# A change to a kernel

A Trainium2 kernel in raw Bass. Each change is traced through the code before it is run; then its result is given, and at the end why.

## The inputs

From the reference program:

~~~python
kernel_name = 'mk_xattn_ffn_d4_seqx_r8_81bec6'
~~~

The reference program's inputs, by name, type and shape:

~~~text
x: float32 [32, 128, 128]
ctx_1024: float32 [32, 128, 128]
fside_Bx16_0: float32 [32, 16]
mask_BxS2_if0: int32 [32, 128]
L0_xattn_w_q: float32 [128, 128]
L0_xattn_b_q: float32 [128]
L0_xattn_w_k: float32 [128, 128]
L0_xattn_b_k: float32 [128]
L0_xattn_w_v: float32 [128, 128]
L0_xattn_b_v: float32 [128]
L0_xattn_w_out: float32 [128, 128]
L0_xattn_b_out: float32 [128]
L0_ffn_w_freq_real: float32 [128, 128]
L0_ffn_w_freq_imag: float32 [128, 128]
L0_ffn_bias: float32 [128]
L1_xattn_Wk: float32 [128, 128]
L1_xattn_bk: float32 [128]
L1_xattn_Wv: float32 [128, 128]
L1_xattn_bv: float32 [128]
L1_xattn_Wq: float32 [128, 128]
L1_xattn_bq: float32 [128]
L1_xattn_Woff: float32 [80, 128]
L1_xattn_boff: float32 [80]
L1_xattn_Wo: float32 [128, 128]
L1_xattn_bo: float32 [128]
L1_ffn_gate_w: float32 [8, 128]
L1_ffn_w_up: float32 [8, 384, 128]
L1_ffn_w_down: float32 [8, 128, 192]
L1_ffn_sg_gate: float32 [192, 128]
L1_ffn_sg_up: float32 [192, 128]
L1_ffn_sg_down: float32 [128, 192]
L2_xattn_ln1_w: float32 [128]
L2_xattn_ln1_b: float32 [128]
L2_xattn_ln2_w: float32 [128]
L2_xattn_ln2_b: float32 [128]
L2_xattn_Wq: float32 [128, 1024]
L2_xattn_Wkv: float32 [128, 2048]
L2_xattn_Wout: float32 [1024, 128]
L2_ffn_router_w: float32 [128, 8]
L2_ffn_router_b: float32 [8]
L2_ffn_w1: float32 [8, 128, 1024]
L2_ffn_w2: float32 [8, 512, 128]
L3_xattn_Wq: float32 [128, 128]
L3_xattn_bq: float32 [128]
L3_xattn_Wk: float32 [128, 128]
L3_xattn_bk: float32 [128]
L3_ffn_gate_w: float32 [64, 128]
L3_ffn_gate_bias: float32 [64]
L3_ffn_Wg: float32 [64, 88, 128]
L3_ffn_Wu: float32 [64, 88, 128]
L3_ffn_Wd: float32 [64, 128, 88]
L3_ffn_Sg: float32 [176, 128]
L3_ffn_Su: float32 [176, 128]
L3_ffn_Sd: float32 [128, 176]
~~~

## The kernel

This version passes the check below. Parts that the changes do not touch are left out, as marked.

~~~python
from contextlib import ExitStack
import numpy as np
import concourse.bass as bass
from concourse import mybir
F32 = mybir.dt.float32
BF16 = mybir.dt.bfloat16
I32 = mybir.dt.int32
U16 = mybir.dt.uint16
U32 = mybir.dt.uint32
ALU = mybir.AluOpType
ACT = mybir.ActivationFunctionType
X = mybir.AxisListType.X
ds = bass.ds
P = 128
B = 32
GB = 4
G = B // GB
GT = GB * P
# ... lines 19 to 21 left out
H = 16
class Counter:
    def __init__(self, sem, per, earlier=0):
        self.sem, self.per, self.credit = sem, per, per + 1 + earlier
# ... lines 26 to 59 left out
    def take(self, n, dt=F32):
        words = n if dt == F32 else (n + 1) // 2
        assert self.used + words <= self.words, (self.used, words, self.words)
        at = self.words - self.used - words if self.from_end else self.used
        v = self.tensor[:, at:at + words]
        self.used += words
        return v if dt == F32 else v.bitcast(dt)
# ... lines 67 to 71 left out
        self.bank = [self.psum[:, i * 512:(i + 1) * 512] for i in range(8)]
# ... lines 73 to 97 left out
def layernorm(core, src, start, dst_natural=None, dst_t=None, t_scale=None, t_bias=None, keep=None):
# ... lines 99 to 164 left out
    def act(a):
        with a.Fori(0, G) as g:
            for half in range(2):
                a.wait_ge(turned.sem, turned.at(g, half + 1))
                out = dst_t[:, ds(g * GT + half * 2 * P, 2 * P)]
                if t_scale is None:
                    ins = nc.scalar.activation(out, core.bank[half][:, 0:2 * P], ACT.Copy)
# ... lines 172 to 178 left out
def stage_attention0(core, arena, start):
    nc, d, bank = core.nc, core.dram, core.bank
    DH, QUADS = P // H, H // GB
    SCALE = 1.0 / DH ** 0.5
# ... lines 183 to 186 left out
    qT, kT = arena.take(GT), arena.take(GT)
    qm = [arena.take(H * P) for _ in range(GB)]
    cT = arena.take(GB * P)
    vaug = arena.take(GB * H * (DH + 1)).rearrange("p (b h e) -> p b h e", b=GB, h=H)
# ... lines 191 to 193 left out
    pT = [arena.take(GT) for _ in range(2)]
    rsum = arena.take(2 * H)
    ao, aoT = arena.take(2 * P), arena.take(2 * P)
# ... lines 197 to 224 left out
    def pool(p):
        nc.gpsimd.memset(vaug[:, :, :, DH:DH + 1], 1.0).then_inc(ones_set, 1)
# ... lines 227 to 230 left out
        def prepare(g, b):
# ... lines 232 to 239 left out
            nc.gpsimd.tensor_tensor(
                qm[b % GB][:, half * P:].rearrange("p (h q) -> p h q", h=half),
                qT[:, b % GB * P:(b % GB + 1) * P].unsqueeze(1).to_broadcast([P, half, P]),
# ... lines 243 to 247 left out
    def dve(v):
        fns["dve"](v)
        v.wait_ge(ones_set, 3)
        def mask_q(g, b):
# ... lines 252 to 254 left out
            nc.vector.tensor_tensor(
                qm[b % GB][:, 0:half * P].rearrange("p (h q) -> p h q", h=half),
                qT[:, b % GB * P:(b % GB + 1) * P].unsqueeze(1).to_broadcast([P, half, P]),
# ... lines 258 to 270 left out
        def normalise(g, b, c):
            v.wait_ge(av.sem, av.at(g, (b + 1) * QUADS))
            o = bank[4 + b % 2][:, 0:H * (DH + 1)].rearrange("p (h e) -> p h e", h=H)
            r = rsum[:, b % 2 * H:b % 2 * H + H]
            c.link(nc.vector.reciprocal(r, o[:, :, DH]))
            v.wait_ge(aot.sem, aot.at(g, b - 1))
            nc.vector.tensor_tensor(ao[:, b % 2 * P:(b % 2 + 1) * P].rearrange("p (h e) -> p h e", h=H),
                                    o[:, :, 0:DH], r.unsqueeze(2).to_broadcast([P, H, DH]), ALU.mult) \
# ... lines 279 to 298 left out
    def pe(t):
# ... lines 300 to 302 left out
        def natural(g, b, quads=range(QUADS)):
# ... lines 304 to 307 left out
            for q in quads:
                t.wait_ge(mx.sem, mx.at(g, b * QUADS + q - 1))
                for i in range(4):
                    h = q * 4 + i
                    ins = nc.tensor.matmul(bank[q % 2][:, i * P:(i + 1) * P], qm[b % GB][:, h * P:(h + 1) * P],
                                           kT[:, b % GB * P:(b % GB + 1) * P], start=True, stop=True)
# ... lines 314 to 320 left out
        def attend(g, b):
            def av_quad(q):
# ... lines 323 to 326 left out
                for i in range(4):
                    h = q * 4 + i
                    ins = nc.tensor.matmul(bank[4 + b % 2][:, h * (DH + 1):(h + 1) * (DH + 1)],
                                           pT[q % 2][:, i * P:(i + 1) * P], vaug[:, b % GB, h, :], start=True, stop=True)
                ins.then_inc(av.sem, 1)
            t.wait_ge(nmc.sem, nmc.at(g, b + 1))
            for q in range(QUADS):
                n = b * QUADS + q
                t.wait_ge(ex.sem, ex.at(g, n - 1))
                nc.tensor.matmul(bank[2 + q % 2][:, :], kT[:, b % GB * P:(b % GB + 1) * P],
# ... lines 337 to 351 left out
        def turn_out(g, b):
            t.wait_ge(aon.sem, aon.at(g, b + 1))
            t.wait_ge(xd.sem, xd.at(g, b))
            nc.tensor.transpose(bank[6][:, 0:P], ao[:, b % 2 * P:(b % 2 + 1) * P], core.ident).then_inc(aot.sem, 1)
# ... lines 356 to 384 left out
    def act(a):
# ... lines 386 to 388 left out
        def copy_max(g, b):
            a.wait_ge(nmt.sem, nmt.at(g, b + 1))
            a.wait_ge(st.sem, st.at(g, (b - 1) * QUADS))
            nc.scalar.activation(nmT[b % 2], bank[7][:, 0:P // 2].bitcast(BF16), ACT.Copy).then_inc(nmc.sem, 1)
# ... lines 393 to 400 left out
        def copy_ao(g, b):
            a.wait_ge(aot.sem, aot.at(g, b + 1))
            a.wait_ge(yd.sem, yd.at(g, b - 1))
            nc.scalar.activation(aoT[:, b % 2 * P:(b % 2 + 1) * P], bank[6][:, 0:P], ACT.Copy).then_inc(aoc.sem, 1)
        def copy_qkv(g, b):
# ... lines 406 to 410 left out
            slot = slice(b % GB * P, (b % GB + 1) * P)
            nc.scalar.activation(qT[:, slot], bank[7][:, P:2 * P], ACT.Identity, bias=bqk[:, 0:1]).then_inc(qkv.sem, 1)
            nc.scalar.activation(kT[:, slot], bank[7][:, 2 * P:3 * P], ACT.Identity, bias=bqk[:, 1:2]) \
                .then_inc(qkv.sem, 1)
            nc.scalar.activation(vaug[:, b % GB, :, 0:DH], bank[7][:, 3 * P:4 * P].rearrange("p (h e) -> p h e", h=H),
                                 ACT.Copy).then_inc(qkv.sem, 1)
# ... lines 417 to 428 left out
def stage_fourier_ffn(core, arena, start):
    nc, d, bank = core.nc, core.dram, core.bank
# ... lines 431 to 435 left out
    xT = arena.take(GT)
# ... lines 437 to 444 left out
    def pool(p):
        fns["pool"](p)
        p.wait_ge(*ln_done)
        with p.Fori(0, G) as g:
            for half in range(2):
                p.wait_ge(yd.sem, yd.at(g, half - 1))
                nc.gpsimd.tensor_copy(xT[:, half * 2 * P:(half + 1) * 2 * P],
                                      xnT[:, ds(g * GT + half * 2 * P, 2 * P)]).then_inc(ct.sem, 1)
# ... lines 453 to 472 left out
    def act(a):
        fns["act"](a)
        a.wait_ge(pre, 1)
        nc.scalar.activation(ab, bank[4][:, 0:2 * P], ACT.Copy).then_inc(prec, 1)
        a.wait_ge(pre, 2)
        nc.scalar.activation(m, bank[5][:, 0:P], ACT.Copy, scale=1.0 / P).then_inc(prec, 1)
    def dve(v):
        fns["dve"](v)
        with v.Fori(0, G) as g:
            for half in range(2):
                v.wait_ge(yd.sem, yd.at(g, half + 1))
                xs = x[:, ds(g * GT + half * 2 * P, 2 * P)]
                nc.vector.tensor_tensor(xs, xs, bank[2 + half][:, 0:2 * P], ALU.add).then_inc(xd.sem, 1)
    return dict(load=load, pool=pool, dve=dve, pe=pe, act=act), [(xd.sem, xd.at(G, 0))]
def stage_attention1(core, arena, start):
    nc, d, bank = core.nc, core.dram, core.bank
    x, xnT, ctxT = core.x, core.xnT, core.ctxT
    NK, DH = 5, P // H
# ... lines 491 to 495 left out
    SCALE = 0.5 / DH ** 0.5
# ... lines 497 to 504 left out
    qpT, qn = arena.take(GT), arena.take(GT)
# ... lines 506 to 508 left out
    rows = arena.take(GB * 2 * P, BF16)
    rT = arena.take(GB * 2 * P, BF16)
    kvs = [arena.take(3 * GT, BF16) for _ in range(2)]
    kvr = arena.take(GT)
    oh = [arena.take(GT, BF16) for _ in range(4)]
    prod = arena.take(QC * 4 * 2 * DH)
    sp_, s2, sc, ee, pw, aw = (arena.take(n) for n in (2 * 2 * R, 2 * R, R, R, R, 2 * R))
    mxs, sm = arena.take(H), arena.take(H)
    gv = [arena.take(2 * R * DH) for _ in range(2)]
    pv = arena.take(2 * R * DH)
    cx, cxT = arena.take(P), arena.take(P)
    G2 = [core.psum[:, 3 * 512:3 * 512 + QC * 128], core.psum[:, 5 * 512:5 * 512 + QC * 128]]
    w_in, set_, pre = core.sem("a1_w_in"), core.sem("a1_set"), core.sem("a1_pre")
# ... lines 522 to 559 left out
    def pool(p):
        for sem, n in start:
            p.wait_ge(sem, n)
        nc.gpsimd.memset(ones, 1.0).then_inc(set_, 1)
        rv = rows.rearrange("p (c r) -> p c r", r=P)
        nc.gpsimd.memset(rv[:, :, 3 * HR:3 * HR + 2], 1.0).then_inc(set_, 1)
        nc.gpsimd.memset(rv[:, :, 3 * HR + 2:P], 0.0).then_inc(set_, 1)
        nc.gpsimd.memset(cT.rearrange("p (b c) -> p b c", c=CW)[:, :, P:CW], 0.0).then_inc(set_, 1)
        fns["pool"](p)
        def split_kv(g, b):
            p.wait_ge(kvd.sem, kvd.at(g, b + 1))
            k3 = kvs[b % 2].rearrange("p (s n) -> p s n", s=3)
            nc.gpsimd.tensor_tensor(k3[:, 1, :], kvr, ones[:, 0:1].to_broadcast([P, GT]), ALU.mult).then_inc(kvl.sem, 1)
            p.wait_ge(kvl.sem, kvl.at(g, 2 * b + 1))
            nc.gpsimd.tensor_tensor(k3[:, 2, :], kvr, k3[:, 1, :], ALU.subtract).then_inc(kvl.sem, 1)
        def weigh_values(g, b):
# ... lines 576 to 578 left out
            nc.gpsimd.tensor_tensor(pv.rearrange("p (r e) -> p r e", e=DH),
                                    gv[b % 2].rearrange("p (r e) -> p r e", e=DH),
                                    aw.unsqueeze(2).to_broadcast([P, 2 * R, DH]), ALU.mult).then_inc(vpd.sem, 1)
# ... lines 582 to 592 left out
    def pe(t):
        fns["pe"](t)
        t.wait_ge(w_in, 64)
        t.wait_ge(set_, 4)
# ... lines 597 to 621 left out
        def sample(g, n):
# ... lines 623 to 630 left out
            for j in range(4):
                r = m * 4 + j
                h = r // NK
                col = (r - c * QC * 4) * 4 * DH
                for s in range(3):
                    ins = nc.tensor.matmul(G2[c % 2][:, col:col + 4 * DH], oh[n % 4][:, j * P:(j + 1) * P],
                                           k5[:, s, :, :, h * DH:(h + 1) * DH], start=s == 0, stop=s == 2)
# ... lines 638 to 649 left out
        with t.Fori(0, G) as g:
            t.wait_ge(rla.sem, rla.at(g, 0))
            t.wait_ge(rlv.sem, rlv.at(g, 0))
            nc.tensor.matmul(bank[0], wq, xnT[:, ds(g * GT, GT)], start=True, stop=True).then_inc(pj.sem, 1)
# ... lines 654 to 665 left out
            for c in range(2 * GB):
                ins = nc.tensor.transpose(bank[0].bitcast(BF16)[:, c * P:(c + 1) * P], rows[:, c * P:(c + 1) * P],
# ... lines 668 to 689 left out
    def act(a):
        fns["act"](a)
        a.wait_ge(w_in, 64)
        def high_part(g, b):
            a.wait_ge(kvp.sem, kvp.at(g, b + 1))
            a.wait_ge(gat.sem, gat.at(g, (b - 1) * QUADS))
            nc.scalar.activation(kvs[b % 2][:, 0:GT], bank[2] if b == 0 else bank[7], ACT.Copy).then_inc(kvh.sem, 1)
# ... lines 697 to 700 left out
        def copy_values(g, b, c):
# ... lines 702 to 704 left out
            nc.scalar.activation(gv[b % 2].rearrange("p (c r e) -> p c r e", c=CH, e=DH)[:, c],
                                 G2[c % 2].rearrange("p (r e) -> p r e", r=n)[:, :, DH:2 * DH], ACT.Copy) \
# ... lines 707 to 710 left out
        def copy_ctx(g, b):
            a.wait_ge(cxt.sem, cxt.at(g, b + 1))
            a.wait_ge(yd.sem, yd.at(g, b))
            nc.scalar.activation(cxT, bank[7][:, 0:P], ACT.Copy).then_inc(cxc.sem, 1)
        with a.Fori(0, G) as g:
# ... lines 716 to 720 left out
            nc.scalar.activation(qn, bank[1], ACT.Copy).then_inc(pc.sem, 1)
            a.wait_ge(pj.sem, pj.at(g, 4))
            nc.scalar.activation(rT, bank[0].bitcast(BF16), ACT.Copy).then_inc(pc.sem, 1)
# ... lines 724 to 744 left out
    def dve(v):
        fns["dve"](v)
        v.wait_ge(w_in, 64)
        v.wait_ge(set_, 4)
# ... lines 749 to 755 left out
        def find_places(g, c):
# ... lines 757 to 776 left out
            rv = rows.rearrange("p (c r) -> p c r", r=P)
# ... lines 778 to 789 left out
        def rest_part(g, b):
            v.wait_ge(kvh.sem, kvh.at(g, b + 1))
            v.wait_ge(kvl.sem, kvl.at(g, 2 * b))
            nc.vector.tensor_tensor(kvr, bank[2] if b == 0 else bank[7], kvs[b % 2][:, 0:GT], ALU.subtract) \
# ... lines 794 to 797 left out
            nc.vector.tensor_scalar(oh[n % 4], bank[n % 3], 0.0, None, ALU.max).then_inc(rlv.sem, 1)
        def key_products(g, b, c, ch):
            v.wait_ge(gat.sem, gat.at(g, b * QUADS + (c + 1) * QC))
            v.wait_ge(pc.sem, pc.at(g, 2))
            g4 = G2[c % 2].rearrange("p (h r e) -> p h r e", h=4, e=2 * DH)[:, :, :, 0:DH]
            q4 = qn[:, b * P + c * 4 * DH:b * P + (c + 1) * 4 * DH].rearrange("p (h e) -> p h e", h=4)
            nc.vector.tensor_tensor(prod.rearrange("p (h r e) -> p h r e", h=4, e=DH), g4,
                                    q4.unsqueeze(2).to_broadcast([P, 4, 2 * NK, DH]), ALU.mult).then_inc(kp.sem, 1)
            v.wait_ge(kp.sem, kp.at(g, b * CH + c + 1))
            ch.link(nc.vector.tensor_reduce(sp_[:, b % 2 * 2 * R + c * 8 * NK:b % 2 * 2 * R + (c + 1) * 8 * NK],
                                            prod.rearrange("p (r e) -> p r e", e=DH), X, ALU.add))
        def scores(g, b, ch):
            ch.link(nc.vector.tensor_tensor(s2, sp_[:, b % 2 * 2 * R:(b % 2 + 1) * 2 * R],
                                            w01[:, b * 2 * R:(b + 1) * 2 * R], ALU.mult))
            ch.link(nc.vector.tensor_reduce(sc, s2.rearrange("p (r i) -> p r i", i=2), X, ALU.add))
            ch.link(nc.vector.tensor_reduce(mxs, sc.rearrange("p (h k) -> p h k", k=NK), X, ALU.max))
            s3 = sc.rearrange("p (h k) -> p h k", k=NK)
            nc.vector.tensor_tensor(s3, s3, mxs.unsqueeze(2).to_broadcast([P, H, NK]), ALU.subtract) \
                .then_inc(scd.sem, 1)
        def weights(g, b, ch):
            v.wait_ge(exd.sem, exd.at(g, b + 1))
            e3 = ee.rearrange("p (h k) -> p h k", k=NK)
            ch.link(nc.vector.tensor_reduce(sm, e3, X, ALU.add))
            ch.link(nc.vector.reciprocal(sm, sm))
            ch.link(nc.vector.tensor_tensor(pw.rearrange("p (h k) -> p h k", k=NK), e3,
                                            sm.unsqueeze(2).to_broadcast([P, H, NK]), ALU.mult))
            nc.vector.scalar_tensor_tensor(aw.rearrange("p (r i) -> p r i", i=2),
                                           w01[:, b * 2 * R:(b + 1) * 2 * R].rearrange("p (r i) -> p r i", i=2), 0.5,
                                           pw.unsqueeze(2).to_broadcast([P, R, 2]), ALU.mult, ALU.mult) \
                .then_inc(awd.sem, 1)
        def sum_values(g, b):
            v.wait_ge(vpd.sem, vpd.at(g, b + 1))
            v.wait_ge(cxt.sem, cxt.at(g, b))
            nc.vector.tensor_reduce(cx.rearrange("p (h e) -> p h e", h=H),
                                    pv.rearrange("p (h r e) -> p h e r", h=H, e=DH), X, ALU.add).then_inc(cxd.sem, 1)
        def update(g, b):
            v.wait_ge(yd.sem, yd.at(g, b + 1))
            xs = x[:, ds((g * GB + b) * P, P)]
            nc.vector.tensor_tensor(xs, xs, bank[7][:, P:2 * P], ALU.add).then_inc(xd.sem, 1)
        with v.Fori(0, G) as g:
            c = Chain(v, chain, g)
            rest_part(g, 0)
            find_places(g, c)
            for s in range(GB + 2):
                b = s
                if s < GB:
                    onehot(g, b * QUADS + 3)
                if 1 <= s <= GB:
                    scores(g, s - 1, c)
                if s < GB:
                    key_products(g, b, 0, c)
                    onehot(g, b * QUADS + 7)
                if s >= 2:
                    update(g, s - 2)
                if 1 <= s <= GB:
                    weights(g, s - 1, c)
                if s < GB:
                    key_products(g, b, 1, c)
                    onehot(g, b * QUADS + 11)
                    if s + 1 < GB:
                        rest_part(g, s + 1)
                    key_products(g, b, 2, c)
                    onehot(g, b * QUADS + 15)
                if 1 <= s <= GB:
                    sum_values(g, s - 1)
                if s < GB:
                    onehot(g, b * QUADS + 19)
                    key_products(g, b, 3, c)
            c.close()
    return dict(load=load, pool=pool, dve=dve, pe=pe, act=act), [(xd.sem, xd.at(G, 0))]
def stage_attention2(core, arena, start):
    nc, d, bank = core.nc, core.dram, core.bank
    x, xnT = core.x, core.xnT
    DH = 64
    TILES = H * DH // P
    QUADS = H // 4
    SCALE = DH ** -0.5
    E1 = DH + 1
    w = arena.take(4 * TILES * P)
    wq, wk, wv, wo = (w[:, i * TILES * P:(i + 1) * TILES * P] for i in range(4))
# ... lines 878 to 884 stand in the diff
    nm2 = [arena.take(P, BF16) for _ in range(2)]
    nmT = [arena.take(P, BF16) for _ in range(2)]
# ... lines 887 to 897 stand in the diff
    ln_x, x_done = layernorm(core, x, [ctx_done], dst_natural=nat_buf)
    ln_xx, xx_done = layernorm(core, nat_buf, [x_done], dst_t=xnT, t_scale=lnp[:, 2:3], t_bias=lnp[:, 3:4])
    pj = core.shared_counter("att_pj", 6 * GB, G)
    qd = core.shared_counter("att_qd", 2 * GB, G)
    kvc = core.shared_counter("att_kvc", 4 * GB, G)
    ct = core.shared_counter("att_ct", GB, G)
    nat = core.shared_counter("att_nat", GB * QUADS, G)
    mx = core.shared_counter("att_mx", GB * QUADS, G)
    nms = core.shared_counter("att_nms", GB, G)
    nmt = core.shared_counter("att_nmt", GB, G)
    nmc = core.shared_counter("att_nmc", GB, G)
    st = core.shared_counter("att_st", GB * QUADS, G)
    ex = core.shared_counter("att_ex", GB * QUADS, G)
    av = core.shared_counter("att_av", GB * QUADS, G)
    aon = core.shared_counter("att_aon", GB * QUADS, G)
    aot = core.shared_counter("att_aot", GB * 2, G)
    aoc = core.shared_counter("att_aoc", GB * 2, G)
    yd = core.shared_counter("att_yd", GB, G)
    xd = core.shared_counter("att_xd", GB, G)
    chain = core.shared_counter("att_chain", GB * (1 + QUADS), G)
    def load(s):
        s.dma_start(w, d["a2_w"]).then_inc(w_in, 16)
        s.dma_start(lnp, d["a2_ln"]).then_inc(w_in, 16)
        s.dma_start(shift, d["a2_shift"]).then_inc(w_in, 16)
        s.dma_start(nat_buf, d["ctx"]).then_inc(ctx_in, 16)
    def pool(p):
        for sem, n in start:
            p.wait_ge(sem, n)
# ... lines 926 to 931 stand in the diff
        with p.Fori(0, G) as g:
            for b in range(GB):
                p.wait_ge(pj.sem, pj.at(g, 6 * (b - GB + 1)))
                nc.gpsimd.tensor_copy(cT[:, b * P:(b + 1) * P], cnT[:, ds((g * GB + b) * P, P)]).then_inc(ct.sem, 1)
# ... lines 936 to 942 stand in the diff
            v.wait_ge(pj.sem, pj.at(g, 6 * b + half + 1))
            for i in range(4):
                t = half * 4 + i
                col = (g * GB + b) * TILES + t
                at = t * GT + b % GB * P
                ins = nc.vector.tensor_scalar(qT[:, at:at + P], bank[6][:, i * P:(i + 1) * P], gain[:, ds(col, 1)],
                                              shift[:, ds(col, 1)], ALU.mult, ALU.add)
            ins.then_inc(qd.sem, 1)
        def row_max(g, b, q):
            n = nm[:, b % 2 * H:b % 2 * H + H]
            v.wait_ge(nat.sem, nat.at(g, b * QUADS + q + 1))
            nc.vector.tensor_reduce(n[:, q * 4:q * 4 + 4], bank[q % 2].rearrange("p (h k) -> p h k", h=4),
                                    X, ALU.max, negate=True).then_inc(mx.sem, 1)
        def split_max(g, b, c):
            n = nm[:, b % 2 * H:b % 2 * H + H]
            v.wait_ge(nmt.sem, nmt.at(g, b - 1))
            v.wait_ge(mx.sem, mx.at(g, (b + 1) * QUADS))
            c.link(nc.vector.tensor_copy(nm2[b % 2][:, 0:H], n))
            nc.vector.tensor_tensor(nm2[b % 2][:, H:2 * H], n, nm2[b % 2][:, 0:H], ALU.subtract) \
                .then_inc(nms.sem, 1)
        def normalise(g, b, q, c):
            n = b * QUADS + q
            v.wait_ge(av.sem, av.at(g, n + 1))
            o = bank[4 + q % 2][:, 0:4 * E1].rearrange("p (h e) -> p h e", h=4)
            r = rsum[:, q % 2 * 4:q % 2 * 4 + 4]
# ... lines 968 to 974 stand in the diff
            v.wait_ge(yd.sem, yd.at(g, b + 1))
            xs = x[:, ds((g * GB + b) * P, P)]
            nc.vector.tensor_tensor(xs, xs, bank[7][:, 2 * P:3 * P], ALU.add).then_inc(xd.sem, 1)
        def step(g, b, c):
            for q in range(QUADS):
                if more(g, b + 2) and q < 2:
                    scale_q(g, b + 2, q)
                if more(g, b + 1):
                    row_max(g, b + 1, q)
                if more(g, b + 1) and q == 3:
                    split_max(g, b + 1, c)
                if q:
                    normalise(g, b, q - 1, c)
            if b:
                update(g, b - 1)
            normalise(g, b, QUADS - 1, c)
        c = Chain(v, chain, 0)
        for b in range(2):
            for half in range(2):
                scale_q(0, b, half)
        for q in range(QUADS):
            row_max(0, 0, q)
        split_max(0, 0, c)
        step(0, 0, c)
        run_sequences(v, step, chain, c.n)
        update(G - 1, GB - 1)
    def pe(t):
        for f in (ln_ctx, ln_xx):
            f["pe"](t)
        t.wait_ge(*xx_done)
        def natural(g, b, q):
# ... lines 1006 to 1014 stand in the diff
            t.wait_ge(nms.sem, nms.at(g, b + 1))
            t.wait_ge(nmc.sem, nmc.at(g, b))
            t.wait_ge(xd.sem, xd.at(g, b - 1))
            nc.tensor.transpose(bank[7][:, 0:P // 2].bitcast(BF16), nm2[b % 2], core.ident_b).then_inc(nmt.sem, 1)
        def project(g, b, k):
            if k == 0:
                t.wait_ge(aoc.sem, aoc.at(g, 2 * (b - 3)))
                t.wait_ge(kvc.sem, kvc.at(g, 4 * b))
            elif k < 3:
                t.wait_ge(qd.sem, qd.at(g, 2 * b + k))
            else:
                t.wait_ge(kvc.sem, kvc.at(g, 4 * b + k - 2))
            if k < 4:
                src, wt = (xnT, wq) if k < 2 else (cnT, wk)
                for i in range(4):
                    tile = k % 2 * 4 + i
                    ins = nc.tensor.matmul(bank[6][:, i * P:(i + 1) * P], wt[:, tile * P:(tile + 1) * P],
                                           src[:, ds((g * GB + b) * P, P)], start=True, stop=True)
            else:
                t.wait_ge(ct.sem, ct.at(g, b + 1))
                ins = nc.tensor.matmul(bank[6], cT[:, b % GB * P:(b % GB + 1) * P], wv[:, k % 2 * GT:(k % 2 + 1) * GT],
                                       start=True, stop=True)
            ins.then_inc(pj.sem, 1)
        def turn_out(g, b, half):
            if half == 0:
                t.wait_ge(aon.sem, aon.at(g, (b + 1) * QUADS))
                t.wait_ge(kvc.sem, kvc.at(g, 4 * (b + 4)) if more(g, b + 3) else kvc.at(G, 0))
            t.wait_ge(aoc.sem, aoc.at(g, 2 * b + half))
            for i in range(4):
                k = half * 4 + i
                ins = nc.tensor.transpose(bank[6][:, i * P:(i + 1) * P], ao[b % 2][:, k * P:(k + 1) * P], core.ident)
            ins.then_inc(aot.sem, 1)
        def project_out(g, b):
            t.wait_ge(aoc.sem, aoc.at(g, 2 * b + 2))
            t.wait_ge(nmc.sem, nmc.at(g, b + 2) if more(g, b + 1) else nmc.at(G, 0))
            t.wait_ge(xd.sem, xd.at(g, b))
            for k in range(TILES):
                ins = nc.tensor.matmul(bank[7][:, 2 * P:3 * P], aoT[:, k * P:(k + 1) * P], wo[:, k * P:(k + 1) * P],
                                       start=k == 0, stop=k == TILES - 1)
            ins.then_inc(yd.sem, 1)
        def av_quad(g, b, q):
            n = b * QUADS + q
            t.wait_ge(ex.sem, ex.at(g, n + 1))
# ... lines 1058 to 1064 stand in the diff
            for q in range(QUADS):
# ... lines 1066 to 1075 stand in the diff
                if more(g, b + 2) and q < 3:
                    project(g, b + 2, 2 * q)
                if b and q == 3:
                    turn_out(g, b - 1, 0)
                if more(g, b + 1):
                    natural(g, b + 1, q)
                if more(g, b + 2) and q < 3:
                    project(g, b + 2, 2 * q + 1)
                if b and q == 3:
                    turn_out(g, b - 1, 1)
                if q:
                    av_quad(g, b, q - 1)
                if b and q == 3:
                    project_out(g, b - 1)
            av_quad(g, b, QUADS - 1)
            if more(g, b + 1):
                turn_max(g, b + 1)
        for b in range(2):
            for k in range(6):
                project(0, b, k)
        for q in range(QUADS):
            natural(0, 0, q)
        turn_max(0, 0)
        step(0, 0)
        run_sequences(t, step)
        turn_out(G - 1, GB - 1, 0)
        turn_out(G - 1, GB - 1, 1)
        project_out(G - 1, GB - 1)
# ... lines 1104 to 1118 stand in the diff
                                 bank[6].rearrange("p (h e) -> p h e", e=DH), ACT.Copy).then_inc(kvc.sem, 1)
        def copy_ao(g, b, half):
            a.wait_ge(aot.sem, aot.at(g, 2 * b + half + 1))
            a.wait_ge(yd.sem, yd.at(g, b))
            nc.scalar.activation(aoT[:, half * GT:(half + 1) * GT], bank[6], ACT.Copy).then_inc(aoc.sem, 1)
        def step(g, b):
            for q in range(QUADS):
                n = b * QUADS + q
                a.wait_ge(st.sem, st.at(g, n + 1))
                a.wait_ge(av.sem, av.at(g, n - 1))
                nc.scalar.activation(pT[q % 2], bank[2 + q % 2], ACT.Exp, scale=SCALE).then_inc(ex.sem, 1)
                for half in range(2):
                    if q == 1 and more(g, b + 2):
                        copy_k(g, b + 2, half)
                    if q == 2 and more(g, b + 2):
                        copy_v(g, b + 2, half)
                    if q == 3 and b:
                        copy_ao(g, b - 1, half)
            if more(g, b + 1):
                copy_max(g, b + 1)
        for b in range(2):
            for f in (copy_k, copy_v):
                for half in range(2):
                    f(0, b, half)
        copy_max(0, 0)
        step(0, 0)
        run_sequences(a, step)
        copy_ao(G - 1, GB - 1, 0)
        copy_ao(G - 1, GB - 1, 1)
    return dict(load=load, pool=pool, dve=dve, pe=pe, act=act), [(xd.sem, xd.at(G, 0))]
def stage_attention3(core, arena, start):
    nc, d, bank = core.nc, core.dram, core.bank
    x, xnT, ctxT = core.x, core.xnT, core.ctxT
    C1 = P + 1
    w, bqk = arena.take(2 * P), arena.take(2)
    ctxa = arena.take(B * C1)
    qT, kT, pT = arena.take(GT), arena.take(GT), arena.take(GT)
    nm, rsum = arena.take(GB), arena.take(GB)
    nm2, nmT = arena.take(GB * P, BF16), arena.take(GB * P, BF16)
    fns, ln_done = layernorm(core, x, start, dst_t=xnT)
    w_in, set_ = core.sem("a3_w_in"), core.sem("a3_set")
    pj = core.shared_counter("att_pj", 2, G)
    pc = core.shared_counter("att_pc", 2, G)
    nat = core.shared_counter("att_nat", 1, G)
    nms = core.shared_counter("att_nms", 1, G)
    nmt = core.shared_counter("att_nmt", 1, G)
    nmc = core.shared_counter("att_nmc", 1, G)
    st = core.shared_counter("att_st", 1, G)
    ex = core.shared_counter("att_ex", 1, G)
    av = core.shared_counter("att_av", 2, G)
    xd = core.shared_counter("att_xd", 2, G)
    chain = core.shared_counter("att_chain", 4, G)
    def load(s):
        s.dma_start(w, d["a3_w"]).then_inc(w_in, 16)
        s.dma_start(bqk, d["a3_bqk"]).then_inc(w_in, 16)
        s.dma_start(ctxa.rearrange("p (b e) -> p b e", e=C1)[:, :, 0:P], d["ctx"].rearrange("p (b d) -> p b d", d=P)) \
            .then_inc(w_in, 16)
    def pool(p):
        for sem, n in start:
            p.wait_ge(sem, n)
        nc.gpsimd.memset(ctxa.rearrange("p (b e) -> p b e", e=C1)[:, :, P:C1], 1.0).then_inc(set_, 1)
        nc.gpsimd.memset(nm2, 0.0).then_inc(set_, 1)
        fns["pool"](p)
    def pe(t):
        fns["pe"](t)
        t.wait_ge(w_in, 48)
        t.wait_ge(set_, 2)
        t.wait_ge(*ln_done)
        with t.Fori(0, G) as g:
            t.wait_ge(pc.sem, pc.at(g, 0))
            nc.tensor.matmul(bank[0], w[:, 0:P], xnT[:, ds(g * GT, GT)], start=True, stop=True).then_inc(pj.sem, 1)
            nc.tensor.matmul(bank[1], w[:, P:2 * P], ctxT[:, ds(g * GT, GT)], start=True, stop=True) \
                .then_inc(pj.sem, 1)
            t.wait_ge(pc.sem, pc.at(g, 2))
            t.wait_ge(nms.sem, nms.at(g, 0))
            for b in range(GB):
                cols = slice(b * P, (b + 1) * P)
                ins = nc.tensor.matmul(bank[2][:, cols], qT[:, cols], kT[:, cols], start=True, stop=True)
            ins.then_inc(nat.sem, 1)
            t.wait_ge(nms.sem, nms.at(g, 1))
            for b in range(GB):
                cols = slice(b * P, (b + 1) * P)
# ... lines 1201 to 1203 left out
            for b in range(GB):
                cols = slice(b * P, (b + 1) * P)
                nc.tensor.matmul(bank[4][:, cols], kT[:, cols], qT[:, cols], start=True, stop=False)
# ... lines 1207 to 1216 left out
    def act(a):
        fns["act"](a)
        a.wait_ge(w_in, 48)
        with a.Fori(0, G) as g:
            a.wait_ge(st.sem, st.at(g, 0))
            for i, dst in enumerate((qT, kT)):
# ... lines 1223 to 1225 left out
            nc.scalar.activation(nmT, bank[3].bitcast(BF16)[:, 0:GT], ACT.Copy).then_inc(nmc.sem, 1)
# ... lines 1227 to 1229 left out
    def dve(v):
        fns["dve"](v)
        v.wait_ge(set_, 2)
# ... lines 1233 to 1252 left out
        self.core, self.e, self.steps = core, experts, steps
# ... lines 1254 to 1385 left out
def stage_experts(tag, make_router, experts, top_k, shared, width, rows, quads, router_bias=None):
    TILES = -(-(B * P * top_k + experts * (P - 1)) // P)
    TILES = -(-TILES // (4 * quads)) * 4 * quads
    tiles = width // rows
    PER = 4 // tiles
    S = 4 // PER
    UNITS = S * quads
    COLS = -(-TILES // P)
    AHEAD = 2 if S == 1 else 1
    def stage(core, arena, start):
        nc, d, bank = core.nc, core.dram, core.bank
# ... lines 1397 to 1413 left out
        scratch = arena.take(n_bufs * GT)
        bufs = [scratch[:, i * GT:(i + 1) * GT] for i in range(n_bufs)]
# ... lines 1416 to 1422 left out
        sorted_y = nc.dram_tensor(f"{tag}_sorted_y", (TILES * P, P), F32, kind="Internal").ap()
# ... lines 1424 to 1426 left out
        LOOPS = TILES // (4 * quads)
# ... lines 1428 to 1467 left out
        xs, xTs, sgs, hs = ([xnT[:, (2 * i + j) * GT:(2 * i + j + 1) * GT] for j in range(2)] for i in range(4))
# ... lines 1469 to 1473 left out
        before = scratch[:, 0:B * experts]
# ... lines 1475 to 1490 left out
        def sp(s):
# ... lines 1492 to 1497 left out
            s.dma_start(down[0:rows], d[f"{tag}_down"]).then_inc(experts_in, 16)
# ... lines 1499 to 1554 left out
        def pe(t):
# ... lines 1556 to 1558 left out
            def shared_part(g, u):
                for k in range(2):
                    if k == 0:
                        t.wait_ge(hd.sem, hd.at(g, u - 1))
                    col = ((experts + u // tiles) * 2 * tiles + k * tiles + u % tiles) * rows
                    nc.tensor.matmul(bank[u % 2 * 2 + k][0:rows, :], up[:, col:col + rows],
                                     xnT[:, ds(g * GT, GT)], start=True, stop=True).then_inc(ud.sem, 1)
            def shared_output(g, e):
                t.wait_ge(hd.sem, hd.at(g, (e + 1) * tiles))
                t.wait_ge(xd.sem, xd.at(g, e - 1))
                for b in range(GB):
                    for k in range(tiles):
                        hk = h[e % 2 * tiles + k]
                        part = (experts + e) * tiles + k
                        ins = nc.tensor.matmul(bank[4 + e % 2][:, b * P:(b + 1) * P], hk[0:rows, b * P:(b + 1) * P],
                                               down[0:rows, part * P:(part + 1) * P],
# ... lines 1575 to 1634 left out
            def turn_hidden(g, u):
                t.wait_ge(hn.sem, hn.at(g, u + 1))
                t.wait_ge(hc.sem, hc.at(g, u - 1))
                for j in range(4):
                    ins = nc.tensor.transpose(bank[6 + u % 2][0:rows, j * P:(j + 1) * P],
                                              hs[u % 2][:, j * rows:(j + 1) * rows], core.ident)
                ins.then_inc(ht.sem, 1)
            def down_products(g, u):
# ... lines 1643 to 1647 left out
                for i, e in enumerate(owners):
                    for k in range(tiles):
                        j = i * tiles + k
                        ins = nc.tensor.matmul(bank[1][:, (s * PER + i) * P:(s * PER + i + 1) * P],
                                               hTs[u % 2][0:rows, j * P:(j + 1) * P],
                                               down[0:rows, ds(e * (tiles * P) + k * P, P)],
# ... lines 1654 to 1668 left out
        def act(a):
# ... lines 1670 to 1675 left out
            if shared:
                with a.Fori(0, G) as g:
                    for u in range(U):
                        a.wait_ge(ud.sem, ud.at(g, 2 * u + 1))
                        a.wait_ge(hd.sem, hd.at(g, u - 1))
                        nc.scalar.activation(sg[u % 2][0:rows], bank[u % 2 * 2][0:rows, :], ACT.Silu) \
                            .then_inc(sd.sem, 1)
            def copy_x(g, q):
                a.wait_ge(xt.sem, xt.at(g, q + 1))
                a.wait_ge(gu.sem, gu.at(g, (q - 1) * S))
                nc.scalar.activation(xTs[q % 2], bank[0], ACT.Copy).then_inc(xc.sem, 1)
# ... lines 1687 to 1691 left out
            def copy_y(g, q):
                a.wait_ge(dn.sem, dn.at(g, (q + 1) * S))
                a.wait_ge(stored[q % 2].sem, stored[q % 2].at(g, 16 * (q // 2)))
                nc.scalar.activation(ys[q % 2], bank[1], ACT.Copy).then_inc(yc.sem, 1)
# ... lines 1696 to 1721 left out
        def dve(v):
            fns["dve"](v)
            v.wait_ge(w_in, loads)
            def shared_hidden(g, u):
# ... lines 1726 to 1729 left out
                nc.vector.tensor_tensor(h[e % 2 * tiles + k][0:rows], sg[u % 2][0:rows],
                                        bank[u % 2 * 2 + 1][0:rows, :], ALU.mult).then_inc(hd.sem, 1)
            def add_shared(g, e):
                v.wait_ge(yd.sem, yd.at(g, e + 1))
                v.wait_ge(xd.sem, xd.at(g, e))
                xs_ = x[:, ds(g * GT, GT)]
# ... lines 1736 to 1811 left out
            def step(g, u, first=False, last=False):
                v.wait_ge(ht.sem, ht.at(g, u + 1))
                v.wait_ge(dn.sem, dn.at(g, u - 1))
                nc.vector.tensor_copy(hTs[u % 2][0:rows], bank[6 + u % 2][0:rows, :]).then_inc(hc.sem, 1)
# ... lines 1816 to 1836 left out
BIAS_ROWS = {"a0_v": P, "a0_out": P, "ffn0": P, "a1_kv": 2 * P, "a1_off": 80, "a1_out": P, "router2": 8}
CONSTS = {"ident": P, "ones_row": P, "ones_row_cut": P, "head_mask": H, "neg_half": B,
          "dft_cos": P, "dft_sin": P, "dft_msin": P}
def build(nc, d, out, last_stage):
    with ExitStack() as ctx:
        core = Core(nc, ctx, d)
        core.x = core.sb("x", B * P)
        core.ctxT = core.sb("ctxT", B * P)
        core.xnT = core.sb("xnT", B * P)
        core.ln_stat, core.ln_moments = core.sb("ln_stat", 6 * B)[:, :], core.sb("ln_moments", 4 * B)
        core.ln_rstd, core.ln_xn = core.sb("ln_rstd", B)[:, :], core.sb("ln_xn", GT)
        consts = core.sb("consts", sum(CONSTS.values()))
        at = 0
# ... lines 1850 to 1852 left out
        core.held = core.sem("held")
        core.ident, core.ones_row = core.const["ident"], core.const["ones_row"]
        core.head_mask, core.neg_half = core.const["head_mask"], core.const["neg_half"]
        bias = core.sb("bias_rows", sum(BIAS_ROWS.values()))
        core.bias, at = {}, 0
# ... lines 1858 to 1861 left out
        core.bias_all, core.bf16_all = bias[:, :], cb[:, :]
        core.ident_b, core.sel_head = cb[:, 0:P], cb[:, P:P + H * P]
        core.earlier_b, core.ones_b = cb[:, P + H * P:2 * P + H * P], cb[:, 2 * P + H * P:3 * P + H * P]
        core.sorted_x = nc.dram_tensor("sorted_x", (SORTED_TILES * P, P), F32, kind="Internal").ap()
# ... lines 1866 to 1938 left out
    earlier = (k[:, None] < k[None, :]).astype(np.float32)
# ... lines 1940 to 1950 left out
def lay_out(a):
    rows = np.zeros((P, sum(BIAS_ROWS.values())), np.float32)
# ... lines 1953 to 1955 left out
    rows[0] = np.concatenate([v for n in BIAS_ROWS for v in parts[n]])
    f32, bf = shape_constants()
    out = {"x": a["x"].transpose(1, 0, 2).reshape(P, -1), "ctx": a["ctx_1024"].transpose(1, 0, 2).reshape(P, -1),
           "ctxT": a["ctx_1024"].transpose(2, 0, 1).reshape(P, -1),
           "consts": f32, "consts_bf16": bf, "bias_rows": rows}
# ... lines 1961 to 2016 left out
~~~

## The check

Each version is built for the chip and then run in the instruction-level simulator with its race detector on. The run must end, and the outputs must be finite and agree with the reference within bounds. A version can fail by a data race, a semaphore race, a deadlock, NaN or inf, wrong values, a read of memory that it has not written, or a refusal by the build. The simulator fills memory that was never written with NaN and refuses most reads of bytes that still belong to an earlier tile. The race detector takes semaphore waits and drains, with what follows from them, as order. Queue order serves between TensorE's matmuls and transposes, except in the row-tile case below; on another engine it does not order a compute instruction's write after an earlier compute instruction's read, whatever the distance. It also counts as data races, when nothing orders them, two engines on one PSUM bank and 32-partition quadrant, reads included; two matmuls from different row tiles of one tiling mode into one bank and quadrant; and two Pool instructions in which different Q7 cores both read or both write the same 16 partitions, the cores being counted from each operand's start partition. A wait on an engine's compute instruction covers its earlier compute instructions. Most reads of SBUF or PSUM bytes last written under another tensor's name are refused, padding included.

## Change 1, to the kernel above

~~~diff
--- before.py
+++ after.py
@@ -878,7 +878,8 @@
     lnp = arena.take(4)
     shift = arena.take(B * TILES)
     nat_buf, gain, cnT = arena.take(B * P), arena.take(B * TILES), arena.take(B * P)
-    qT, kT = arena.take(TILES * GT), arena.take(TILES * GT)
+    qT = arena.take(TILES * GT)
+    kT2 = arena.take(2 * TILES * GT).rearrange("p (s n) -> p s n", s=2)
     cT = arena.take(GT)
     vaug = arena.take(GB * H * E1).rearrange("p (b h e) -> p b h e", b=GB, h=H)
     nm = arena.take(2 * H)
@@ -887,11 +888,8 @@
     pT = [arena.take(GT) for _ in range(2)]
     rsum = arena.take(2 * 4)
     ao, aoT = [arena.take(H * DH) for _ in range(2)], arena.take(H * DH)
-    def head(q, i):
-        return q // 2 * 8 + 2 * i + q % 2
-    def rows_of(buf, h, b):
-        part, b = slice(h % 2 * DH, h % 2 * DH + DH), b % GB
-        return buf[part, h // 2 * GT + b * P:h // 2 * GT + (b + 1) * P]
+    def columns(t, b):
+        return slice(t * GT + b % GB * P, t * GT + (b % GB + 1) * P)
     w_in, ctx_in, set_, gain_set = (core.sem(f"a2_{n}") for n in ("w_in", "ctx_in", "set", "gain_set"))
     ln_ctx, ctx_done = layernorm(core, nat_buf, [(ctx_in, 16), (w_in, 48)] + start, dst_t=cnT,
                                  t_scale=lnp[:, 0:1], t_bias=lnp[:, 1:2])
@@ -926,6 +924,7 @@
         nc.gpsimd.memset(vaug[:, :, :, DH:E1], 1.0).then_inc(set_, 1)
         for t in nm2:
             nc.gpsimd.memset(t, 0.0).then_inc(set_, 1)
+        nc.gpsimd.memset(kT2.rearrange("p s n -> p (s n)"), 0.0).then_inc(set_, 1)
         for f in (ln_ctx, ln_x, ln_xx):
             f["pool"](p)
         p.wait_ge(*ctx_done)
@@ -936,7 +935,7 @@
     def dve(v):
         for f in (ln_ctx, ln_x, ln_xx):
             f["dve"](v)
-        v.wait_ge(set_, 3)
+        v.wait_ge(set_, 4)
         nc.vector.tensor_scalar(gain, shift, 1.0, None, ALU.add).then_inc(gain_set, 1)
         v.wait_ge(gain_set, 1)
         def scale_q(g, b, half):
@@ -968,7 +967,7 @@
             c.link(nc.vector.reciprocal(r, o[:, :, DH]))
             if q == 0:
                 v.wait_ge(aot.sem, aot.at(g, 2 * (b - 1)))
-            out = ao[b % 2].rearrange("p (o i s e) -> p o i s e", o=2, i=4, s=2)[:, q // 2, :, q % 2, :]
+            out = ao[b % 2][:, q * 4 * DH:(q + 1) * 4 * DH].rearrange("p (h e) -> p h e", h=4)
             nc.vector.tensor_tensor(out, o[:, :, 0:DH], r.unsqueeze(2).to_broadcast([P, 4, DH]), ALU.mult) \
                 .then_inc(aon.sem, 1)
         def update(g, b):
@@ -1006,9 +1005,9 @@
             if q == 0:
                 t.wait_ge(kvc.sem, kvc.at(g, 4 * b + 4))
             t.wait_ge(mx.sem, mx.at(g, b * QUADS + q - 1))
-            for i in range(4):
-                h = head(q, i)
-                ins = nc.tensor.matmul(bank[q % 2][:, i * P:(i + 1) * P], rows_of(qT, h, b), rows_of(kT, h, b),
+            for i in range(2):
+                at = columns(2 * q + i, b)
+                ins = nc.tensor.matmul(bank[q % 2][:, i * 2 * P:(i + 1) * 2 * P], qT[:, at], kT2[:, :, at],
                                        start=True, stop=True)
             ins.then_inc(nat.sem, 1)
         def turn_max(g, b):
@@ -1058,7 +1057,7 @@
             t.wait_ge(aon.sem, aon.at(g, n - 1))
             for i in range(4):
                 ins = nc.tensor.matmul(bank[4 + q % 2][:, i * E1:(i + 1) * E1], pT[q % 2][:, i * P:(i + 1) * P],
-                                       vaug[:, b % GB, head(q, i), :], start=True, stop=True)
+                                       vaug[:, b % GB, q * 4 + i, :], start=True, stop=True)
             ins.then_inc(av.sem, 1)
         def step(g, b):
             t.wait_ge(nmc.sem, nmc.at(g, b + 1))
@@ -1066,10 +1065,10 @@
                 n = b * QUADS + q
                 t.wait_ge(ex.sem, ex.at(g, n - 1))
                 for i in range(4):
-                    h = head(q, i)
+                    k = q * 4 + i
+                    at = columns(k // 2, b)
                     out = bank[2 + q % 2][:, i * P:(i + 1) * P]
-                    nc.tensor.matmul(out, rows_of(kT, h, b), rows_of(qT, h, b), start=True, stop=False)
-                    k = q * 4 + i
+                    nc.tensor.matmul(out, kT2[:, k % 2, at], qT[:, at], start=True, stop=False)
                     ins = nc.tensor.matmul(out, core.sel_head[:, k * P:(k + 1) * P], nmT[b % 2],
                                            start=False, stop=True)
                 ins.then_inc(st.sem, 1)
@@ -1104,15 +1103,18 @@
     def act(a):
         for f in (ln_ctx, ln_xx):
             f["act"](a)
-        a.wait_ge(set_, 3)
+        a.wait_ge(set_, 4)
         def copy_max(g, b):
             a.wait_ge(nmt.sem, nmt.at(g, b + 1))
             a.wait_ge(st.sem, st.at(g, (b - 1) * QUADS))
             nc.scalar.activation(nmT[b % 2], bank[7][:, 0:P // 2].bitcast(BF16), ACT.Copy).then_inc(nmc.sem, 1)
         def copy_k(g, b, half):
             a.wait_ge(pj.sem, pj.at(g, 6 * b + half + 3))
-            out = kT.rearrange("p (t b k) -> p t b k", b=GB, k=P)[:, half * 4:half * 4 + 4, b % GB, :]
-            nc.scalar.activation(out, bank[6].rearrange("p (t k) -> p t k", k=P), ACT.Copy).then_inc(kvc.sem, 1)
+            for s in range(2):
+                rows = slice(s * DH, (s + 1) * DH)
+                out = kT2[rows, s, :].rearrange("p (t b k) -> p t b k", b=GB, k=P)[:, half * 4:half * 4 + 4, b % GB, :]
+                ins = nc.scalar.activation(out, bank[6][rows, :].rearrange("p (t k) -> p t k", k=P), ACT.Copy)
+            ins.then_inc(kvc.sem, 1)
         def copy_v(g, b, half):
             a.wait_ge(pj.sem, pj.at(g, 6 * b + half + 5))
             nc.scalar.activation(vaug[:, b % GB, half * H // 2:(half + 1) * H // 2, 0:DH],
~~~

### Trace

1. The diff, hunk by hunk.
 - Allocation: `kT` (TILES*GT = 4096 words) becomes `kT2`, 2*4096 words seen as [P, 2, 4096].
 - Helpers: `head` and `rows_of` go, and `columns(t, b)` comes in.
 - Pool: one memset of all of `kT2`, `set_` +1.
 - DVE: `set_` wait 3 → 4.
 - `normalise`: the output becomes contiguous columns of `ao[b % 2]`.
 - `natural`: four 64-row matmuls into `bank[q % 2]` become two full-height ones of 256 columns.
 - `av_quad`: the `vaug` head index becomes `q * 4 + i`.
 - PE `step`: score matmuls into `bank[2 + q % 2]` use `kT2[:, k % 2, at]` and `qT[:, at]`.
 - ACT: `set_` wait 3 → 4, and `copy_k` issues two half-height activations from `bank[6]`, one `kvc` increment.

2. Space. Words of this stage: w 4096, lnp 4, shift 256, nat_buf 4096, gain 256, cnT 4096, qT 4096, kT2 8192, cT 512, vaug 4*16*65 = 4160, nm 32, nm2 128, nmT 128, pT 1024, rsum 8, ao and aoT 3072. The sum is 34,156 words = 136,624 bytes. Visible fixed tensors: x, ctxT, xnT 12,288; LN pieces 192+128+32+512 = 864; consts 816; bias rows 856; bf16 constants at least 3*128 + 2048 = 2432 elements, 1216 words. That is 16,040 words = 64,160 bytes. Together 200,784 bytes, about 196 KiB, against the roughly 208 KiB that the Trainium skill's SBUF page gives as usable. The visible sum leaves about 12 KiB. The arena's own word count, which `take` asserts on, is in left-out lines, so a small refusal risk stays.

3. Does growth collide with a neighbouring stage's loads? `take` can allocate from the end, so stages may share the arena from two sides. This stage's own DMA destinations (`w`, `lnp`, `shift`, `nat_buf`) are taken before `kT2`, so their places do not move. How the next stage's load is held back is in left-out lines. The new memset itself sits after `for sem, n in start: p.wait_ge(sem, n)`, so the preceding stage's completion precedes it.

4. `set_` count. Pool increments: vaug 1, two `nm2` tiles 2, `kT2` 1, total 4. DVE and ACT both wait for 4, and no other `set_` wait appears in this stage. All increments come from one engine. The total is reachable: Pool waits only on `start` before them. No deadlock arises.

5. Who writes `kT2` before PE reads it? Zeros: Pool memset, full 128 partitions, 8192 contiguous fp32 words. Data: `copy_k` with s = 0 writes partitions 0–63 of plane 0; s = 1 writes partitions 64–127 of plane 1. The remaining halves, 64–127 of plane 0 and 0–63 of plane 1, stay zero for the whole stage, because no other line writes them. Is the memset ordered before the ACT writes over the same bytes? Yes, by `a.wait_ge(set_, 4)`. Is it ordered before the PE reads of the zero halves? PE has no direct `set_` wait, but `natural` waits `kvc.at(g, 4 * b + 4)`, whose increments ACT makes after its `set_` wait. The order follows from the chain Pool → ACT → PE.

6. `copy_k` by hand, b = 0, half = 1, s = 1. Input `bank[6][64:128, :]` as [64, 4, 128]; output `kT2[64:128, 1, :]` as t b k, tiles 4:8, slot 0, also [64, 4, 128]. Start partition is 64 on both sides, and ScalarE may read PSUM and write SBUF. Column = t*512 + (b%4)*128 + k, exactly `columns(t, b)`. Two activations, one increment on the last: is the first one covered? A wait on an engine's compute instruction covers its earlier compute instructions, and the Trainium skill's PSUM page calls the ScalarE queue strict FIFO. `kvc` still gets 2 (K) + 2 (V) = 4 per b, so the counter declared as `4 * GB` agrees. `project`, which overwrites `bank[6]`, still waits on that `kvc` value, so neither half's read is overtaken.

7. Slot reuse. Taking b = 4 in the running sequence, `copy_k` writes slot 0, last read for b = 0. It waits on `pj` for product 6*4 + half + 3, issued by PE in step 2. PE's score matmuls for b = 0 were issued in step 0, and matmuls complete in program order, per the tensor engine page. The write is behind the reads. In step 2 the live slots are 2 (scores) and 3 (`natural`); slot 0 is neither. The next group continues the same modulus, since `b % GB` wraps at 4.

8. `natural` values. q = 1, i = 0: tile 2, `qT[:, 1024:1152]` stationary, `kT2[:, :, 1024:1152]` moving, [128, 2, 128], output columns 0:256. Plane 0 multiplies only partitions 0–63, giving head 4; plane 1 gives head 5. i = 1 gives heads 6 and 7. In general column block j of quad q holds head 4q + j. For q = 3, i = 1 the tile is 7, whose end at slot 3 is 3584+512 = 4096, in bounds. Output 1 KiB each, both within one bank. Is a 3-D moving operand against a 2-D output accepted? The passing `sample` matmul gives `k5[:, s, :, :, h * DH:...]` against a 2-D slice of `G2`, so the builder takes that form. The plane step of 4096 elements is a free-dimension step within the tensor's row and fits the 16-bit step field the SBUF page describes.

9. Maximum. `row_max` reduces 4 blocks into `n[:, q*4:q*4+4]`, now heads 4q..4q+3. `split_max` and the transpose keep that index in rows k and 16+k. In `step`, k = q*4 + i selects row k through `sel_head[:, k * P:...]`, and the product uses tile k // 2 and plane k % 2, which is head k. For k = 13: tile 6, plane 1, head 13; the maximum agrees. The group `start=True, stop=False` then `start=False, stop=True` closes before the next start clears the bank's bits, so no partial sum is lost. All operands now use 128 rows, so different row tiles no longer arise here.

10. Values side. `av_quad` pairs `pT` block i (head 4q+i) with `vaug[:, b % GB, q*4+i, :]`, and `copy_v` fills heads in natural order. `normalise` for q = 2 writes `ao[:, 512:768]` as [P, 4, 64], heads 8–11. All four quads fill 1024 columns once, so the transpose of block k sees heads 2k and 2k+1, the layout `wo` had before: the old strided view placed head 8(q//2)+2i+q%2 at that same head index. `turn_out` waits `aon` for all four quads before reading. The WAR wait on `aot` at q == 0 protects the whole `ao` tile and is unaffected.

11. Bank sharing. `copy_k` reads `bank[6]` for slightly longer in two pieces. The next PE write there waits on `kvc` or, through `turn_out`, on `kvc` and `aoc`; DVE's `scale_q` reads follow `pj` and precede PE's next product through `qd`. Could both readers overlap? `project` for k = 2 waits `qd` at 2b+2 before producing what `copy_k` reads. That closes it.

12. Could the zero halves bring NaN? `qT` is written over all 128 partitions by `scale_q` before `natural`: `project` k = 2 waits on `qd` 2b+2, and `natural` waits on later `kvc`. Zero times a finite value is zero.

13. Weighing. No fault follows from the printed lines. The riskiest new access is PE reading the Pool-written zero halves of `kT2`, closed by `a.wait_ge(set_, 4)` together with PE's wait on `kvc`. What remains is the left-out arena size and the stage overlap rules. The forecast is a pass.

Verdict before the run: it passes the check (chance of passing: 88 in 100).

### Result

The version passed the check. It also gave the right result on a Trainium2 chip.

## Why change 1 passed

A near version failed with a data race:

~~~text
RaceCondition: Serialization hazard (Pool instruction with Q7 core 4 writing SBUF partitions 64-79 then Pool instruction with Q7 core 0 writing SBUF partitions 64-79): the earlier instruction is Pool instruction #420 and engine Pool is only synchronized with Pool instructions through #289 when the current instruction issues; two Q7 cores both reading, or both writing, the same 16 SBUF partitions at the same time can corrupt data and hang the Pool engine (seen on trn2 hardware). Make the Pool engine wait for the earlier instruction's completion before it issues the current one.
Earlier instruction:
[cut]
~~~

From that version to this one:

~~~diff
--- before.py
+++ after.py
@@ -925,6 +925,5 @@
         for t in nm2:
             nc.gpsimd.memset(t, 0.0).then_inc(set_, 1)
-        nc.gpsimd.memset(kT2[DH:P, 0, :], 0.0).then_inc(set_, 1)
-        nc.gpsimd.memset(kT2[0:DH, 1, :], 0.0).then_inc(set_, 1)
+        nc.gpsimd.memset(kT2.rearrange("p s n -> p (s n)"), 0.0).then_inc(set_, 1)
         for f in (ln_ctx, ln_x, ln_xx):
             f["pool"](p)
@@ -937,5 +936,5 @@
         for f in (ln_ctx, ln_x, ln_xx):
             f["dve"](v)
-        v.wait_ge(set_, 5)
+        v.wait_ge(set_, 4)
         nc.vector.tensor_scalar(gain, shift, 1.0, None, ALU.add).then_inc(gain_set, 1)
         v.wait_ge(gain_set, 1)
@@ -1105,5 +1104,5 @@
         for f in (ln_ctx, ln_xx):
             f["act"](a)
-        a.wait_ge(set_, 5)
+        a.wait_ge(set_, 4)
         def copy_max(g, b):
             a.wait_ge(nmt.sem, nmt.at(g, b + 1))
~~~

The easiest place to break is the zeroing of `kT2` on Pool, which has no wait between its memsets. The single `nc.gpsimd.memset(kT2.rearrange("p s n -> p (s n)"), 0.0)` covers all 128 partitions from partition 0, as do the `vaug` and `nm2` memsets just before it. In each of them core k therefore writes partitions 16k to 16k+15, and no two cores share a block.

The near version instead had `nc.gpsimd.memset(kT2[DH:P, 0, :], 0.0)`, starting at partition 64. The cores are counted from the operand's start partition, so core 0 wrote partitions 64-79, which core 4 writes in a full-height memset. That is the message's pair. The message gives #420 as the earlier instruction without its text. It is likely the second `nm2` memset. Pool was synchronized with itself only through #289. The rule comes from the message and the check's text: two Q7 cores both writing the same 16 partitions need a completion wait between the instructions, even when the bytes differ. The GPSIMD page agrees that consecutive Pool instructions are no barrier between cores.

The `set_` waits guard the later accesses: four increments, DVE and ACT wait for 4, and PE reads `kT2` only after ACT's `kvc` increments.

The trace in hindsight. Steps 4 and 5 carried the forecast: `set_` reaches 4, and the zero halves reach PE through ACT's `kvc`. Steps 6 to 10 support it with the indices, which recount correctly, as does the 200,784-byte sum in step 2. The trace missed one real risk: it never compared the new memset's start partition with its Pool neighbours, which is what the near version's run tests. Steps 2 and 3 left the arena size and the stage overlap open on left-out lines; the result settles both for this build. Step 8's doubt about the 3-D moving operand is settled too, on the simulator and on the chip. Pool work inside `layernorm` is left out, so its start partitions cannot be recounted.

To carry over. When a change adds a Pool memset over part of the partitions, compare its start partition with the neighbouring unwaited Pool instructions: different starts can put two Q7 cores on the same 16 partitions even when the bytes are disjoint.
